# A change to a kernel

A Trainium2 kernel in raw Bass. Each change is traced through the code before it is run; then its result is given, and at the end why.

## The inputs

From the reference program:

~~~python
kernel_name = 'mk_adj_ffn_d1_adj_r2_b9e5c7'
_drawn_inputs = setup_inputs
def setup_inputs(seed: int=0):
    np.random.seed(seed)
    _w = jnp.asarray
    def _rec_inputs():
        import jax
        import jax.numpy as jnp
        _gk = jax.random.key(seed)
        x = -0.0002928 + 1 * jax.random.normal(jax.random.fold_in(_gk, 1), (2048, 512), jnp.float32)
        _a = jax.random.bernoulli(jax.random.fold_in(_gk, 2), 0.00390625, (2048, 2048))
        _a = jnp.logical_or(_a, jnp.swapaxes(_a, -1, -2))
        _a = jnp.logical_or(_a, jnp.eye(2048, dtype=bool))
        _af = _a.astype(jnp.float32)
        adj = _af
        return (x, adj)
    x, adj = _rec_inputs()
    def _L0_gnn_setup():
        import jax, jax.numpy as jnp
        import numpy as np
        N = 2048
        D_IN = 512
        H = 16
        DH = D_IN // H
        ALPHA = 0.2
        MASK_VAL = -65500.0
        key = jax.random.key(seed)
        ks = jax.random.split(key, 7)
        x = jax.random.normal(ks[0], (N, D_IN), dtype=jnp.float32)
        adj = jax.random.randint(ks[1], (N, N), 0, 2).astype(jnp.float32)
        s = 1.0 / np.sqrt(D_IN)
        W_seq = jax.random.normal(ks[2], (D_IN, D_IN), dtype=jnp.float32) * s
        a1 = jax.random.normal(ks[3], (DH,), dtype=jnp.float32) / np.sqrt(DH)
        a2 = jax.random.normal(ks[4], (DH,), dtype=jnp.float32) / np.sqrt(DH)
        W_out = jax.random.normal(ks[5], (D_IN, D_IN), dtype=jnp.float32) * s
        b_out = jax.random.normal(ks[6], (D_IN,), dtype=jnp.float32) * 0.01
        return {'x': x, 'adj': adj, 'W_seq': W_seq, 'a1': a1, 'a2': a2, 'W_out': W_out, 'b_out': b_out}
    _L0_gnn_all = _L0_gnn_setup()
    _L0_gnn_in = {k: v for k, v in _L0_gnn_all.items() if k in ('W_seq', 'a1', 'a2', 'W_out', 'b_out')}
    del _L0_gnn_all
    def _L0_ffn_setup():
        import jax, jax.numpy as jnp
        import numpy as np
        key = jax.random.key(seed)
        ks = jax.random.split(key, 6)
        B, S, D, F, E = (4, 1024, 512, 2048, 4)
        sd = 1.0 / np.sqrt(D)
        sf = 1.0 / np.sqrt(F)
        return {'x': jax.random.normal(ks[0], (B, S, D), jnp.float32), 'router_w': jax.random.normal(ks[1], (D, E), jnp.float32) * sd, 'w1': jax.random.normal(ks[2], (E, D, F), jnp.float32) * sd, 'b1': jnp.zeros((E, F), jnp.float32), 'w2': jax.random.normal(ks[3], (E, F, D), jnp.float32) * sf, 'b2': jnp.zeros((E, D), jnp.float32)}
    _L0_ffn_all = _L0_ffn_setup()
    _L0_ffn_in = {k: v for k, v in _L0_ffn_all.items() if k in ('router_w', 'w1', 'b1', 'w2', 'b2')}
    del _L0_ffn_all
    return {'x': x, 'adj': adj, 'L0_gnn_W_seq': _L0_gnn_in['W_seq'], 'L0_gnn_a1': _L0_gnn_in['a1'], 'L0_gnn_a2': _L0_gnn_in['a2'], 'L0_gnn_W_out': _L0_gnn_in['W_out'], 'L0_gnn_b_out': _L0_gnn_in['b_out'], 'L0_ffn_router_w': _L0_ffn_in['router_w'], 'L0_ffn_w1': _L0_ffn_in['w1'], 'L0_ffn_b1': _L0_ffn_in['b1'], 'L0_ffn_w2': _L0_ffn_in['w2'], 'L0_ffn_b2': _L0_ffn_in['b2']}
def setup_inputs(seed=0):
    import zlib
    import numpy as np
    out = dict(_drawn_inputs(seed))
    spreads = {'L0_ffn_b1': (0.0, 0.471), 'L0_ffn_b2': (0.0, 0.313)}
    factors = {}
    for name, (base, spread) in spreads.items():
        noise = np.random.default_rng([zlib.crc32(name.encode()), seed]).standard_normal(out[name].shape)
        drawn = base * np.exp(spread * noise) if base else spread * noise
        out[name] = jnp.asarray(drawn.astype(out[name].dtype))
    for name, factor in factors.items():
        out[name] = (out[name] * factor).astype(out[name].dtype)
    return out
~~~

## The kernel

This version passes the check below. Parts that the changes do not touch are left out, as marked.

~~~python
import concourse.bass as bass
from concourse import mybir
from contextlib import ExitStack
def gat_moe_kernel(nc, x, adj, w_seq, a1, a2, w_out, b_out, router_w, w1, b1, w2, b2, out):
    fp32, fp16, bf16, i32 = mybir.dt.float32, mybir.dt.float16, mybir.dt.bfloat16, mybir.dt.int32
    fp8, u8, i8 = mybir.dt.float8e4, mybir.dt.uint8, mybir.dt.int8
    MINUS_ONE_FP8 = 184.0
    SEVEN_BITS = 127.0
    ALU = mybir.AluOpType
    ACT = mybir.ActivationFunctionType
    X = mybir.AxisListType.X
    ds = bass.ds
    P = 128
    N, D = x.shape
    DH = a1.shape[0]
    H = D // DH
    NT = N // P
    KC = D // P
    C = DH + 1
# ... lines 20 to 25 left out
    SCALE = 256.0
    UNSCALE = 1.0 / (SCALE * SCALE)
# ... lines 28 to 36 left out
    STEPS_ACT = NT - len(ON_DVE)
    LOGITS_AT = 5
# ... lines 39 to 44 stand in the diff
    FQ = 4
    SLOTS_MOE = (N + E * (SLOT - 1)) // SLOT
    CH = 2 * KC
    W = D + 2
    FRONT = (SLOTS_MOE + 1) // 2
    HALF = KC * F
    WHOLE = 4 * HALF
# ... lines 52 to 56 left out
    with ctx:
        at = [16512]
        def sb(name, shape, dt, offset=None):
            size = {fp32: 4, i32: 4, fp16: 2, bf16: 2, u8: 1, i8: 1}[dt]
            for n in shape[1:]:
                size *= n
            if offset is None:
                offset = at[0]
                at[0] += (size + 31) // 32 * 32
            return nc.alloc_sbuf_tensor_at(name, shape, dt, offset=offset)
# ... lines 67 to 69 left out
        ones = sb("ones", [P, P], fp32)
        eps_col = sb("eps_col", [P, 1], fp32)
        rw = sb("rw", [P, KC, E], fp32)
        rw_sum = sb("rw_sum", [P, E], fp32)
# ... lines 74 to 77 left out
        slot_low = sb("slot_low", [P, E, N // SLOT], fp32)
        per_token = sb("per_token", [P, NT], fp32)
# ... lines 80 to 85 stand in the diff
        gate_hl = sb("gate_hl", [P, NT, 2], fp16)
        b1_all = sb("b1_all", [P, E * FC], fp32)
        eps1 = sb("eps1", [P, 1], fp32)
        factors_region = at[0]
# ... lines 90 to 96 left out
        at[0] = 27360
# ... lines 98 to 102 left out
        vext_region = w0_region + 4 * WHOLE
# ... lines 104 to 112 left out
        at[0] = vext_region
        vext = sb("vext", [P, NT, H, C], fp32)
# ... lines 115 to 117 left out
        at[0] = bd_region
# ... lines 119 to 138 left out
        at[0] = gr_region
# ... lines 140 to 148 left out
        assert at[0] <= stage_region
        wprod_t = sb("wprod", [P, 2, KC, D], fp32, offset=vext_region)
        wprod = [wprod_t[:, i, :, :] for i in range(2)]
        at[0] = wo_f_region
# ... lines 153 to 159 stand in the diff
        px = [sb(f"px{b}", [P, D], fp32) for b in range(2)]
        assert at[0] == wo_f_region + 4 * KC * D
        at[0] = bd_region + WHOLE
        hn = [sb(f"hn{b}", [P, D], fp32) for b in range(2)]
        h_hl = [sb(f"h_hl{b}", [P, 2, D], fp16) for b in range(2)]
        z = [sb(f"z{b}", [P, D], fp32) for b in range(2)]
        zneg = [sb(f"zneg{b}", [P, D], fp32) for b in range(2)]
        ez = [sb(f"ez{b}", [P, D], fp32) for b in range(2)]
# ... lines 168 to 173 stand in the diff
        from_token = sb("from_token", [P, SLOTS_MOE], i32)
        to_token = sb("to_token", [P, SLOTS_MOE], i32)
        row_gate = sb("row_gate", [P, SLOTS_MOE], fp32)
        pad_row = sb("pad_row", [P, SLOTS_MOE], fp32)
        expert_of = sb("expert_of", [P, SLOTS_MOE], i32)
        ready_of = sb("ready_of", [P, SLOTS_MOE], i32)
# ... lines 180 to 186 stand in the diff
        sooner = sb("sooner", [P, E - 1, E - 1], fp32)
        place = sb("place", [P, E - 1], fp32)
        nth = sb("nth", [P, E - 1, E - 1], fp32)
        what = sb("what", [P, 4, E - 1], fp32)
        picked = sb("picked", [P, 4, E - 1, E - 1], fp32)
# ... lines 192 to 197 stand in the diff
        stage = [sb(f"stage{b}", [P, F], fp32) for b in range(2)]
        at[0] = routing_region
# ... lines 200 to 203 left out
        before = sb("before", [P, NT, E], fp32)
# ... lines 205 to 221 left out
        wall = sb("wall", [P, 2 * WHOLE], fp16, offset=w0_region)
        w0_hi_lo = [[wall[:, (2 * i + k) * HALF:(2 * i + k + 1) * HALF].rearrange("p (c f) -> p c f", f=F) for k in range(2)] for i in range(2)]
        at[0] = vext_region
        xg = [sb(f"xg{b}", [P, W], fp32) for b in range(3)]
# ... lines 226 to 231 left out
        b2_all = sb("b2_all", [P, E, D], fp32)
        lo_hot = sb("lo_hot", [P, NT, P], fp16)
# ... lines 234 to 236 left out
        psum = ctx.enter_context(nc.psum_tensor("psum", [P, 8, 512], fp32))
        bank = [psum[:, i, :] for i in range(8)]
        sums = psum[:, :, :].rearrange("p a (b c) -> p (a b) c", b=2)
        wsp = nc.dram_tensor("wsp", [E, 4, P, HALF], fp16, kind="Internal").ap()
        x1_dram = nc.dram_tensor("x1_dram", [N, W], fp32, kind="Internal").ap()
        s1_dram = nc.dram_tensor("s1_dram", [H, N], fp32, kind="Internal").ap()
        def sem(name):
            return ctx.enter_context(nc.semaphore(name))
        passed = sem("passed")
        consts, consts0 = sem("consts"), sem("consts0")
        x_loaded = [sem(f"x_loaded{b}") for b in range(2)]
        adj_loaded = [sem(f"adj_loaded{b}") for b in range(2)]
        wq_loaded, wo_loaded, a_loaded, bo_loaded = sem("wq_loaded"), sem("wo_loaded"), sem("a_loaded"), sem("bo_loaded")
        wprod_done = sem("wprod_done")
        wprep = sem("wprep")
        whi_done = sem("whi_done")
        wlo_done = sem("wlo_done")
# ... lines 254 to 265 left out
        step_ready, g_ready, g_used = sem("step_ready"), sem("g_ready"), sem("g_used")
        group_done, group_read, on_dve = sem("group_done"), sem("group_read"), sem("on_dve")
# ... lines 268 to 274 stand in the diff
        bn2_done, mv2_done, x1tr_done, x1T_done, logit_mm, srw_mm = (sem(n) for n in ("bn2_done", "mv2_done", "x1tr_done", "x1T_done", "logit_mm", "srw_mm"))
        route, route_mm, route_act, plan = sem("route"), sem("route_mm"), sem("route_act"), sem("plan")
        hot, hot_mm, rows_known, tables = sem("hot"), sem("hot_mm"), sem("rows_known"), sem("tables")
        stage_loaded = [sem(f"stage_loaded{b}") for b in range(2)]
        w1_ready, w2_ready, slot_w1, slot_w2 = sem("w1_ready"), sem("w2_ready"), sem("slot_w1"), sem("slot_w2")
# ... lines 280 to 285 left out
        def at_least(eng, s, n):
            if not isinstance(n, int) or n > 0:
                eng.wait_ge(s, n)
# ... lines 289 to 291 left out
        def chain(eng, s, ins, n):
            ins.then_inc(s, 1)
            eng.wait_ge(s, n)
# ... lines 295 to 300 left out
        def pipeline(eng, first, steady, ebbing, end, body):
            def turn(i, b, k):
                def tile(lag):
                    if isinstance(i, int):
                        t = i + lag
                        return (t, t % 2, t // 2) if 0 <= t < NT else None
                    return i + lag, (b + lag) % 2, k + (b + lag) // 2
                return tile
            for i in range(first, steady):
                body(i, turn(i, i % 2, i // 2))
            if steady < ebbing:
                with eng.Fori(steady // 2, ebbing // 2) as k:
                    for b in range(2):
                        body(None, turn(2 * k + b, b, k))
            for i in range(ebbing, end):
                body(i, turn(i, i % 2, i // 2))
        FIRST_STAGE = (-2, 4, NT - 2, NT + 1)
        LAST_STAGE = (-1, NT + 5, NT + 5, NT + 5)
# ... lines 319 to 324 stand in the diff
        @block.sync
        def _(sp):
            def load_tile(t, b):
                at_least(sp, xs_done, t - 1)
                sp.dma_start(x_in[b][:, :], x_t[:, ds(t, 1), :]).then_inc(x_loaded[b], 16)
                at_least(sp, cast_done, t - 1)
                sp.dma_start(adj_in[b][:, :], adj_t[:, ds(t, 1), :]).then_inc(adj_loaded[b], 16)
            sp.dma_start(x_in[0][:, :], x_t[:, 0, :]).then_inc(x_loaded[0], 16)
            sp.dma_start(wf[:, :, :], w_seq.rearrange("(c p) n -> p c n", p=P)).then_inc(wq_loaded, 16)
            sp.dma_start(aw[:, 0, :], a1.partition_broadcast(P)).then_inc(a_loaded, 16)
            sp.dma_start(aw[:, 1, :], a2.partition_broadcast(P)).then_inc(a_loaded, 16)
            sp.dma_start(adj_in[0][:, :], adj_t[:, 0, :]).then_inc(adj_loaded[0], 16)
            load_tile(1, 1)
            sp.dma_start(rw[:, :, :], router_w.rearrange("(c p) e -> p c e", p=P)).then_inc(rw_loaded, 16)
# ... lines 339 to 345 left out
            def load_row(h):
                if h >= 2:
                    sp.wait_ge(g_ready, NT * (h - 1))
                sp.dma_start(s1row[h % 2][:, :], s1_dram[h, :].partition_broadcast(P)).then_inc(s1_loaded[h % 2], 16)
# ... lines 350 to 354 left out
            def load_pre(g):
                c = g % CH
                sp.dma_start(stage[g % 2][:, :] if c < KC else stage[g % 2][:, :].rearrange("p (q d) -> p q d", d=D),
                             weights_in(1 + g // CH, c)).then_inc(pre_loaded[g % 2], 16)
            def store_pre(g):
                e, c = 1 + g // CH, g % CH
                sp.wait_ge(pre_lo, g + 1)
                for k in range(2):
                    sp.dma_start(wsp[e, 2 * (c // KC) + k, :, (c % KC) * F:(c % KC + 1) * F], pre_hl[g % 2][:, k, :]).then_inc(pre_stored[g % 2], 16)
# ... lines 364 to 368 left out
            for h in range(H):
# ... lines 370 to 372 left out
                        load_pre(g + 2)
# ... lines 374 to 381 stand in the diff
                             weights_in(0, c)).then_inc(stage_loaded[c % 2], 16)
            def store_chunk(c):
                sp.wait_ge(w_lo_done, c + 1)
                for k in range(2):
                    sp.dma_start(wsp[0, 2 * (c // KC) + k, :, (c % KC) * F:(c % KC + 1) * F], w0_hi_lo[c // KC][k][:, c % KC, :]).then_inc(e0_stored, 16)
# ... lines 387 to 427 stand in the diff
                sp.wait_ge(w2_ready, 32 * (r + 1))
                e = sp.value_load(reload_i[0:1, r:r + 1], min_val=0, max_val=E - 1)
                home = sp.value_load(reload_i[0:1, E - 1 + r:E + r], min_val=0, max_val=WHOLE)
                used = sp.value_load(reload_i[0:1, 2 * (E - 1) + r:2 * (E - 1) + r + 1], min_val=1, max_val=SLOTS_MOE)
                read = sp.value_load(reload_i[0:1, 3 * (E - 1) + r:3 * (E - 1) + r + 1], min_val=FQ, max_val=FQ * SLOTS_MOE)
                for i, (over, n, ready) in enumerate(((up_mm, read, w1_ready), (down_mm, used, w2_ready))):
                    wait_apart(sp, over, n)
                    if r == 0 and i == 0:
                        sp.wait_ge(e0_stored, 32 * CH)
                    for k in range(2):
                        sp.dma_start(wall[:, ds(home + (2 * i + k) * HALF, HALF)], wsp[ds(e, 1), 2 * i + k, :, :].rearrange("a p f -> p (a f)")).then_inc(ready, 16)
            sp.wait_ge(w1_ready, 32 * E)
            sp.wait_ge(w2_ready, 32 * E)
        @block.gpsimd
        def _(pool):
            pool.memset(ones[:, :], 1.0).then_inc(consts0, 1)
            pool.memset(eps_col[:, :], EPS / (SCALE * SCALE)).then_inc(consts0, 1)
# ... lines 445 to 451 stand in the diff
            pool.iota(row_no[:, :], pattern=[[P, 1]], base=N + 1, channel_multiplier=1, allow_small_or_imprecise_dtypes=True).then_inc(consts, 1)
            pool.iota(iota16[:, :], pattern=[[1, P]], base=0, channel_multiplier=0, allow_small_or_imprecise_dtypes=True).then_inc(consts, 1)
            two_ends = list_no[:, :].rearrange("p (k b) -> p k b", b=2)
            pool.iota(two_ends[:, :, 0], pattern=[[1, FRONT]], base=0, channel_multiplier=0, allow_small_or_imprecise_dtypes=True).then_inc(consts, 1)
            pool.iota(two_ends[:, :, 1], pattern=[[-1, FRONT]], base=SLOTS_MOE - 1, channel_multiplier=0, allow_small_or_imprecise_dtypes=True).then_inc(consts, 1)
            pool.iota(slot_no[:, :], pattern=[[1, SLOTS_MOE]], base=0, channel_multiplier=0, allow_small_or_imprecise_dtypes=True).then_inc(consts, 1)
            pool.iota(slot_low[:, :, :], pattern=[[0, E], [SLOT, N // SLOT]], base=0, channel_multiplier=0, allow_small_or_imprecise_dtypes=True).then_inc(consts, 1)
            pool.wait_ge(consts, 8)
            pool.memset(slot_low[:, :, 0:1], -1.0).then_inc(consts, 1)
            for m in (ident16, identb, identf):
                pool.affine_select(out=m[:, :], in_=ones[:, :], compare_op=ALU.is_equal, fill=0.0,
                                   base=0, pattern=[[-1, P]], channel_multiplier=1).then_inc(consts, 1)
# ... lines 464 to 466 left out
            with nc.allow_non_contiguous_dma(reason="one bias per partition, once"):
# ... lines 468 to 483 stand in the diff
            def load_rows(t):
                at_least(pool, row_done, t - 2)
                pool.wait_ge(next_from, t + 1)
                pool.indirect_dma_start(out=xg[t % 3][:, :], out_offset=None, in_=x1_dram,
                                        in_offset=bass.IndirectOffsetOnAxis(ap=from_now[t % 3][:, 0:1], axis=0)).then_inc(xg_loaded[t % 3], 16)
            def await_weights(t):
                ready = pool.value_load(ready_of[0:1, t:t + 1], min_val=32, max_val=32 * E)
                wait_apart(pool, w1_ready, ready)
# ... lines 492 to 497 left out
            for t in range(SLOTS_MOE):
# ... lines 499 to 506 left out
                pool.indirect_dma_start(out=out, out_offset=bass.IndirectOffsetOnAxis(ap=to_now[t % 2][:, 0:1], axis=0),
                                        in_=y_sb[t % 2][:, :], in_offset=None).then_inc(out_stored[t % 2], 16)
# ... lines 509 to 511 left out
        def _(act):
# ... lines 513 to 518 left out
            def first_stage(i, tile):
# ... lines 520 to 522 left out
                if tile(1):
                    t, b, k = tile(1)
                    act.wait_ge(mv_done, t + 1)
                    act.activation(std[b][:, :], mv[b][:, 1:2], ACT.Sqrt, bias=eps_col[:, :],
                                   scale=1.0 / (SCALE * SCALE)).then_inc(std_done, 1)
# ... lines 528 to 543 left out
                if tile(-1):
                    t, b, k = tile(-1)
                    act.wait_ge(proj_done, t + 1)
                    act.activation(vext[:, ds(t, 1), :, 0:DH].rearrange("p a h d -> p (a h) d"), bank[2 + b].rearrange("p (h d) -> p h d", d=DH),
                                   ACT.Copy, scale=UNSCALE).then_inc(vals_done, 1)
# ... lines 549 to 551 left out
            act.activation(fac_d[:, :, :], sy[:, :, :], ACT.Exp, scale=ALPHA).then_inc(factors_act, 1)
            act.activation(fac_r[:, :, :], sr[:, :, :], ACT.Exp).then_inc(factors_act, 1)
            def split_hi(g):
                act.wait_ge(pre_loaded[g % 2], 16 * (g // 2 + 1))
                at_least(act, pre_stored[g % 2], 32 * (g // 2))
                act.activation(pre_hl[g % 2][:, 0, :], stage[g % 2][:, :], ACT.Copy, scale=SCALE).then_inc(pre_hi, 1)
            for h in range(H):
                act.wait_ge(s1_loaded[h % 2], 16 * (h // 2 + 1))
                for j in range(NT):
# ... lines 561 to 565 left out
                    act.activation(gm[j][:, :], s1row[h % 2][:, :], ACT.Relu, bias=steep_bias[:, j, h:h + 1], scale=STEEP).then_inc(step_ready, 1)
            def chunk_hi(c):
                act.wait_ge(stage_loaded[c % 2], 16 * (c // 2 + 1))
                dst = w0_hi_lo[c // KC][0][:, c % KC, :]
                act.activation(dst, stage[c % 2][:, :], ACT.Copy, scale=SCALE).then_inc(w_hi_done, 1)
# ... lines 571 to 580 stand in the diff
                    at_least(act, logit_mm, t - 1)
                    act.activation(x1T[b][:, :, :].rearrange("p c q -> p (c q)"), bank[4 + b], ACT.Copy).then_inc(x1T_done, 1)
                if tile(0):
                    t, b, k = tile(0)
                    act.wait_ge(htr_done, t + 1)
                    at_least(act, out_mm, t - 1)
# ... lines 587 to 598 stand in the diff
                    at_least(act, htr_done, t - 1)
                    act.activation(h_hl[b][:, 0, :], hn[b][:, :], ACT.Copy, scale=SCALE).then_inc(h_hi_done, 1)
            pipeline(act, *LAST_STAGE, last_stage)
            act.wait_ge(mv2_done, NT)
# ... lines 603 to 609 stand in the diff
                act.activation(xg_hl[:, 0, :], xn[:, :], ACT.Copy, scale=SCALE).then_inc(xg_hi_done, 1)
            def rows_T(t):
                act.wait_ge(xgtr_done, t + 1)
                at_least(act, up_mm, FQ * (t - 1))
# ... lines 614 to 620 stand in the diff
                e = act.value_load(expert_of[0:1, t:t + 1], min_val=0, max_val=E - 1)
                b1_now = b1_all[:, ds(e * FC, FC)]
                for f in range(FC):
# ... lines 624 to 627 left out
                    act.activation(hid[g % 2][:, q, :], bank[g][:, q * P:(q + 1) * P], ACT.Gelu_apprx_tanh, bias=b1_now[:, f:f + 1], scale=UNSCALE).then_inc(gelu_done, 1)
# ... lines 629 to 633 left out
        def _(dve):
            pass
            def weights():
# ... lines 637 to 639 left out
                for i in range(2):
# ... lines 641 to 644 left out
                    dve.tensor_reduce(wa[:, :, i * H:(i + 1) * H], wprod[i].rearrange("p c (h d) -> p c h d", d=DH), X, ALU.add).then_inc(wprep, 1)
                dve.wait_ge(consts, 12)
# ... lines 647 to 752 left out
            def split_lo(g):
                dve.wait_ge(pre_hi, g + 1)
                at_least(dve, pre_stored[g % 2], 32 * (g // 2))
                dve.scalar_tensor_tensor(pre_hl[g % 2][:, 1, :], stage[g % 2][:, :], SCALE, pre_hl[g % 2][:, 0, :], ALU.mult, ALU.subtract).then_inc(pre_lo, 1)
            def head(h, first, last):
# ... lines 758 to 760 left out
                for j in range(NT):
                    if j in PRE_AT and PRE_AT.index(j) < len(PRE_OF[h]):
                        split_lo(PRE_OF[h][PRE_AT.index(j)])
                    if j in ON_DVE:
                        if not first:
                            dve.wait_ge(g_used, NT * (h - 1) + j + 1)
                        dve.tensor_scalar(gm[j][:, :], s1row[hh][:, :], neg_s2[:, j, h:h + 1], SEVEN_BITS, ALU.is_gt, ALU.mult).then_inc(on_dve, 1)
                        dve.wait_ge(on_dve, len(ON_DVE) * h + ON_DVE.index(j) + 1)
# ... lines 769 to 771 left out
                    step = gm[j].bitcast(i32)
                    dve.tensor_tensor(step[:, :], step[:, :], adj8[:, j, :].bitcast(i32), ALU.bitwise_and).then_inc(g_ready, 1)
# ... lines 774 to 781 left out
            for k in range(BD_STEPS):
# ... lines 783 to 788 stand in the diff
                combine(H - 1, k)
            def chunk_lo(c):
                dve.wait_ge(w_hi_done, c + 1)
                hi, lo = (w0_hi_lo[c // KC][k][:, c % KC, :] for k in range(2))
                dve.scalar_tensor_tensor(lo, stage[c % 2][:, :], SCALE, hi, ALU.mult, ALU.subtract).then_inc(w_lo_done, 1)
            def last_stage(i, tile):
                if tile(0):
# ... lines 796 to 814 stand in the diff
                    at_least(dve, x1tr_done, t - 2)
                    dve.scalar_tensor_tensor(x1_now[t % 3][:, :], z[b][:, :], -1.0, px[b][:, :], ALU.add, ALU.add).then_inc(x1_done, 1)
                    dve.wait_ge(x1_done, t + 1)
# ... lines 818 to 831 stand in the diff
            def free_step(ins):
                steps_done[0] += 1
                ins.then_inc(route, 1)
            def await_steps():
                dve.wait_ge(route, steps_done[0])
            def over_e(a):
# ... lines 838 to 846 stand in the diff
            step(dve.reciprocal(mv2[:, :, 1:2], std2[:, :].rearrange("p (t a) -> p t a", a=1)))
            dve.wait_ge(logit_mm, NT)
            step(dve.tensor_tensor(raw[:, :, :], bank[6][:, 0:NT * E].rearrange("p (t e) -> p t e", e=E), shift[:, :, :], ALU.subtract))
            step(dve.tensor_tensor(logit[:, :, :], raw[:, :, :], mv2[:, :, 1:2].to_broadcast([P, NT, E]), ALU.mult))
# ... lines 851 to 885 left out
            step(dve.scalar_tensor_tensor(upto[:, :, :], over_t(first_slot[:, :]), float(SLOT), upto[:, :, :], ALU.mult, ALU.add))
            step(dve.tensor_tensor(upto[:, :, :], upto[:, :, :], onehot[:, :, :], ALU.mult))
            step(dve.reduce_sum(total[:, :], upto[:, :, :], X))
            step(dve.tensor_scalar(row_i[:, :], total[:, :], -1.0, None, ALU.add))
# ... lines 890 to 902 stand in the diff
            def rows_step(ins):
                n_rows[0] += 1
                chain(dve, rows_known, ins, n_rows[0])
            rows = bank[0][:, 0:SLOTS_MOE]
# ... lines 907 to 911 left out
            def name_to(t):
                at_least(dve, out_stored[t % 2], 16 * (t // 2))
# ... lines 914 to 920 stand in the diff
            rows_step(dve.tensor_reduce(row_gate[:, :], bank[1][:, 0:2 * SLOTS_MOE].rearrange("p (v s) -> p s v", v=2), X, ALU.add))
# ... lines 922 to 931 left out
            def rows_xn(t):
                dve.wait_ge(xg_loaded[t % 3], 16 * (t // 3 + 1))
                at_least(dve, xg_lo_done, t)
                dve.tensor_scalar(xn[:, :], xg[t % 3][:, 0:D], xg[t % 3][:, D:D + 1], xg[t % 3][:, D + 1:W], ALU.subtract, ALU.mult).then_inc(xn_done, 1)
            def rows_lo(t):
                dve.wait_ge(xg_hi_done, t + 1)
                dve.scalar_tensor_tensor(xg_hl[:, 1, :], xn[:, :], SCALE, xg_hl[:, 0, :], ALU.mult, ALU.subtract).then_inc(xg_lo_done, 1)
            def finish_rows(t, e):
                b = t % 2
                if t == 0:
                    dve.wait_ge(b2_loaded, 16)
                dve.wait_ge(down_mm, t + 1)
                at_least(dve, out_stored[b], 16 * (t // 2))
                dve.scalar_tensor_tensor(y_sb[b][:, :], bank[4 + b], 1.0 / (SCALE * HSCALE), b2_all[:, ds(e, 1), :].rearrange("p a d -> p (a d)"), ALU.mult, ALU.add).then_inc(y_done, 1)
                dve.wait_ge(y_done, t + 1)
                dve.scalar_tensor_tensor(y_sb[b][:, :], y_sb[b][:, :], row_gate[:, t:t + 1], xg[t % 3][:, 0:D], ALU.mult, ALU.add).then_inc(row_done, 1)
            ends = last_slot[:, 0:E - 1]
            plan_step(dve.tensor_tensor(past[:, :, :], list_no[:, 0:SLOTS_MOE].rearrange("p (s a) -> p s a", a=1).to_broadcast([P, SLOTS_MOE, E - 1]),
                                        over_s(ends), ALU.is_ge))
            plan_step(dve.reduce_sum(slot_f[:, :], past[:, :, :], X))
# ... lines 952 to 958 stand in the diff
            plan_step(dve.scalar_tensor_tensor(turned[:, :], ends, -2.0, turned[:, :], ALU.mult, ALU.add))
            plan_step(dve.tensor_scalar(until[:, :], turned[:, :], float(2 * SLOTS_MOE), None, ALU.add))
            plan_step(dve.tensor_tensor(what[:, 0, :], slot_no[:, 0:E - 1], at_front[:, :], ALU.add))
            plan_step(dve.tensor_scalar(what[:, 1, :], at_front[:, :], -float(WHOLE), float(WHOLE), ALU.mult, ALU.add))
# ... lines 963 to 967 left out
            plan_step(dve.tensor_tensor(picked[:, :, :, :], what[:, :, :].rearrange("p v (a k) -> p v a k", a=1).to_broadcast([P, 4, E - 1, E - 1]),
                                        nth[:, :, :].rearrange("p (a r) k -> p a r k", a=1).to_broadcast([P, 4, E - 1, E - 1]), ALU.mult))
            plan_step(dve.reduce_sum(reload_f[:, :].rearrange("p (v r) -> p v r", v=4), picked[:, :, :, :], X))
            dve.tensor_copy(reload_i[:, :], reload_f[:, :]).then_inc(tables, 1)
            plan_step(dve.tensor_tensor(used_f[:, :, :], slot_no[:, :].rearrange("p (s a) -> p s a", a=1).to_broadcast([P, SLOTS_MOE, E - 1]),
# ... lines 973 to 979 stand in the diff
                    name_from(t + 2)
                name_to(t)
                for g in range(FQ):
# ... lines 983 to 988 left out
                    dve.scalar_tensor_tensor(hidT[:, 1, g * FQ:(g + 1) * FQ, :], hid[g % 2][:, :, :], HSCALE, hidT[:, 0, g * FQ:(g + 1) * FQ, :], ALU.mult, ALU.subtract).then_inc(hid_lo, 1)
# ... lines 990 to 996 left out
        def _(pe):
            pe.wait_ge(consts, 12)
            terms = [(c, s, w) for c in range(KC) for s, w in ((0, 0), (0, 1), (1, 0))]
            ends = {0: dict(start=True, stop=False), len(terms) - 1: dict(start=False, stop=True)}
# ... lines 1001 to 1067 left out
            for h in range(H):
                head(h, h % 2, h == 0)
# ... lines 1070 to 1076 stand in the diff
                    t, b, k = tile(-4)
                    pe.wait_ge(x1_done, t + 1)
                    at_least(pe, x1T_done, t - 1)
                    for c in range(KC):
                        ins = pe.transpose(bank[4 + b][:, c * P:(c + 1) * P], x1_now[t % 3][:, c * P:(c + 1) * P], identf[:, :])
                    ins.then_inc(x1tr_done, 1)
                if tile(0):
                    t, b, k = tile(0)
                    pe.wait_ge(h_lo_done, t + 1)
                    at_least(pe, hT_done, t - 1)
                    dst = bank[b].bitcast(fp16)
                    for n in range(2 * KC):
                        ins = pe.transpose(dst[:, n * P:(n + 1) * P], h_hl[b][:, n // KC, (n % KC) * P:(n % KC + 1) * P], ident16[:, :])
                    ins.then_inc(htr_done, 1)
# ... lines 1091 to 1118 stand in the diff
            def row_transposes(t):
                pe.wait_ge(xg_lo_done, t + 1)
# ... lines 1121 to 1178 left out
~~~

## The check

Each version is built for the chip and then run in the instruction-level simulator with its race detector on. The run must end, and the outputs must be finite and agree with the reference within bounds. A version can fail by a data race, a semaphore race, a deadlock, NaN or inf, wrong values, a read of memory that it has not written, or a refusal by the build. The simulator fills memory that was never written with NaN and refuses most reads of bytes that still belong to an earlier tile.

## Change 1, to the kernel above

~~~diff
--- before.py
+++ after.py
@@ -39,6 +39,9 @@
     EXP_AT = LOGITS_AT + 8
     ONEHOT_AT = EXP_AT + 7
     ROUTE_STEPS = ONEHOT_AT + 21
+    CHUNK_TURN = (0, 1, 3, 5, 7, 9, 11, 13)
+    BIAS_TERMS = 3
+    BIAS_STEPS = 7
     E, F = b1.shape
     FC = F // P
     SLOT = P
@@ -80,6 +83,9 @@
         zero_t = sb("zero_t", [P, NT], fp32)
         after = sb("after", [P, P], fp32)
         iota16 = sb("iota16", [P, P], fp16)
+        scale_rows = sb("scale_rows", [P, P], fp16)
+        warm = sb("warm", [P, 1], fp32)
+        later = sb("later", [P, 2], fp32)
         list_no = sb("list_no", [P, 2 * FRONT], fp32)
         row_no = sb("row_no", [P, 1], fp32)
         gate = sb("gate", [P, NT], fp32)
@@ -153,7 +159,7 @@
         wo_f = sb("wo_f", [P, KC, D], fp32)
         wo_hi = sb("wo_hi", [P, KC, D], fp16)
         wo_lo = sb("wo_lo", [P, KC, D], fp16)
-        bo_bc = sb("bo_bc", [P, D], fp32)
+        bo_terms = sb("bo_terms", [P, D], fp16)
         tables_region = at[0]
         at[0] = wo_f_region
         hT = [sb(f"hT{b}", [P, 2, KC, P], fp16) for b in range(2)]
@@ -168,6 +174,13 @@
         x1_now = [sb(f"x1_now{b}", [P, D], fp32) for b in range(3)]
         x1T = [sb(f"x1T{b}", [P, KC, P], fp32) for b in range(2)]
         assert at[0] <= vext_region, (at[0], vext_region)
+        at[0] -= 8 * D * 2
+        bo_in = sb("bo_in", [P, D], fp32)
+        bo_up = sb("bo_up", [P, D], fp32)
+        bo_rest = sb("bo_rest", [P, D], fp32)
+        bo_hi = sb("bo_hi", [P, D], fp16)
+        bo_mid = sb("bo_mid", [P, D], fp16)
+        assert at[0] <= vext_region, (at[0], vext_region)
         at[0] = tables_region
         rden = [sb(f"rden{b}", [P, H], fp32) for b in range(2)]
         stats2 = sb("stats2", [P, NT, 6], fp32)
@@ -180,7 +193,7 @@
         row_i = sb("row_i", [P, NT], i32)
         lo_i = sb("lo_i", [P, NT], i32)
         hi_i = sb("hi_i", [P, NT], i32)
-        lo_16 = sb("lo_16", [P, NT], fp16)
+        lo_f = sb("lo_f", [P, NT], fp32)
         at_front = sb("at_front", [P, E - 1], fp32)
         turned = sb("turned", [P, E - 1], fp32)
         until = sb("until", [P, E - 1], fp32)
@@ -192,6 +205,7 @@
         reload_f = sb("reload_f", [P, 4 * (E - 1)], fp32)
         reload_i = sb("reload_i", [P, 4 * (E - 1)], i32)
         from_now = [sb(f"from_now{b}", [P, 1], i32) for b in range(3)]
+        from_first = sb("from_first", [P, 1], i32)
         to_now = [sb(f"to_now{b}", [P, 1], i32) for b in range(2)]
         assert at[0] <= stage_region, at[0]
         at[0] = stage_region
@@ -268,7 +282,8 @@
         comb, comb_done = sem("comb"), sem("comb_done")
         px_loaded = [sem(f"px_loaded{b}") for b in range(2)]
         rden_done, hn_done, h_hi_done, h_lo_done, htr_done, hT_done = (sem(n) for n in ("rden_done", "hn_done", "h_hi_done", "h_lo_done", "htr_done", "hT_done"))
-        out_mm, z_done, zneg_done, ez_done, elu_done, x1_done = (sem(n) for n in ("out_mm", "z_done", "zneg_done", "ez_done", "elu_done", "x1_done"))
+        out_mm, zneg_done, ez_done, elu_done, x1_done = (sem(n) for n in ("out_mm", "zneg_done", "ez_done", "elu_done", "x1_done"))
+        bo_step, tried, first_row = sem("bo_step"), sem("tried"), sem("first_row")
         rw_loaded, b1_loaded, b2_loaded = sem("rw_loaded"), sem("b1_loaded"), sem("b2_loaded")
         x1_stored = [sem(f"x1_stored{b}") for b in range(3)]
         e0_stored, stats_stored = sem("e0_stored"), sem("stats_stored")
@@ -319,6 +334,8 @@
         def multiply_weights(eng, i):
             return eng.tensor_tensor(wprod[i].rearrange("p c (h d) -> p (c h) d", d=DH), wf[:, :, :].rearrange("p c (h d) -> p (c h) d", d=DH),
                                      aw[:, i:i + 1, :].to_broadcast([P, KC * H, DH]), ALU.mult)
+        def out_bank(t):
+            return bank[(2, 3, 7)[t % 3]]
         def tile_group(a, g):
             return a[:, g * GT:(g + 1) * GT, :]
         block = ctx.enter_context(nc.Block())
@@ -374,8 +391,7 @@
                 if h + 2 < H:
                     load_row(h + 2)
             sp.dma_start(wo_f[:, :, :], w_out.rearrange("(c p) n -> p c n", p=P)).then_inc(wo_loaded, 16)
-            sp.dma_start(bo_bc[:, :], b_out.partition_broadcast(P)).then_inc(bo_loaded, 16)
-            sp.wait_ge(comb_done, H)
+            sp.dma_start(bo_in[0:BIAS_TERMS, :], b_out.partition_broadcast(BIAS_TERMS)).then_inc(bo_loaded, 16)
             def load_chunk(c):
                 at_least(sp, w_lo_done, c - 1)
                 sp.dma_start(stage[c % 2][:, :] if c < KC else stage[c % 2][:, :].rearrange("p (q d) -> p q d", d=D),
@@ -387,41 +403,36 @@
             def store_x1(t):
                 sp.wait_ge(x1_done, t + 1)
                 sp.dma_start(x1_t[:, t, 0:D], x1_now[t % 3][:, :]).then_inc(x1_stored[t % 3], 16)
+            load_chunk(0)
+            load_chunk(1)
             sp.wait_ge(wlo_done, 3)
             for b in range(2):
                 sp.wait_ge(pre_stored[b], 32 * (PRE // 2))
+            sp.wait_ge(comb_done, H)
             for t in range(2):
                 sp.dma_start(px[t][:, :], x_t[:, t, :]).then_inc(px_loaded[t], 16)
-            for c in range(3):
-                load_chunk(c)
             for t in range(2, NT):
                 sp.wait_ge(x1_done, t - 1)
                 sp.dma_start(px[t % 2][:, :], x_t[:, t, :]).then_inc(px_loaded[t % 2], 16)
                 store_x1(t - 2)
-                if t + 1 < KC + 2:
-                    load_chunk(t + 1)
-                elif t < NT - 2:
-                    if t - (KC + 1) < KC:
-                        store_chunk(t - (KC + 1))
+                for c in range(CH):
+                    if max(CHUNK_TURN[c] + 1, 2) == t:
+                        if c + 2 < CH:
+                            load_chunk(c + 2)
+                        store_chunk(c)
+                if t in (9, 11):
+                    k = (t - 9) // 2
+                    sp.dma_start(wall[:, WHOLE + k * HALF:WHOLE + (k + 1) * HALF], wsp[E - 1, k, :, :]).then_inc(w1_ready, 16)
             for t in range(NT - 2, NT):
                 store_x1(t)
-            load_chunk(KC + 2)
             sp.wait_ge(route, LOGITS_AT - 2)
             with nc.allow_non_contiguous_dma(reason="two numbers a row, once"):
                 sp.dma_start(x1_t[:, :, D:W], mv2[:, :, :]).then_inc(stats_stored, 16)
-            sp.dma_start(b2_all[:, :, :], b2.rearrange("e d -> (e d)").partition_broadcast(P)).then_inc(b2_loaded, 16)
-            for b in range(3):
-                sp.wait_ge(x1_stored[b], 16 * ((NT + 2 - b) // 3))
-            sp.wait_ge(stats_stored, 16)
-            load_chunk(KC + 3)
             for b in range(2):
                 sp.wait_ge(xg_loaded[b], 16)
-            for k in range(2):
-                sp.dma_start(wall[:, WHOLE + k * HALF:WHOLE + (k + 1) * HALF], wsp[E - 1, k, :, :]).then_inc(w1_ready, 16)
+            sp.dma_start(b2_all[:, :, :], b2.rearrange("e d -> (e d)").partition_broadcast(P)).then_inc(b2_loaded, 16)
             for k in range(2):
                 sp.dma_start(wall[:, WHOLE + (2 + k) * HALF:WHOLE + (3 + k) * HALF], wsp[E - 1, 2 + k, :, :]).then_inc(w2_ready, 16)
-            for c in range(KC, CH):
-                store_chunk(c)
             sp.wait_ge(tables, 3)
             for r in range(E - 1):
                 sp.wait_ge(w1_ready, 32 * (r + 1))
@@ -445,7 +456,8 @@
             pool.memset(eps1[:, :], EPS).then_inc(consts0, 1)
             pool.memset(after[:, :], 0.0).then_inc(consts0, 1)
             pool.memset(zero_t[:, :], 0.0).then_inc(consts0, 1)
-            pool.wait_ge(consts0, 5)
+            pool.memset(scale_rows[:, :], SCALE).then_inc(consts0, 1)
+            pool.wait_ge(consts0, 6)
             pool.affine_select(out=after[:, :], in_=after[:, :], compare_op=ALU.is_ge, fill=-1.0,
                                base=0, pattern=[[1, P]], channel_multiplier=-1).then_inc(consts, 1)
             pool.iota(token_no[:, :], pattern=[[P, NT]], base=1, channel_multiplier=1, allow_small_or_imprecise_dtypes=True).then_inc(consts, 1)
@@ -468,16 +480,11 @@
                 pool.dma_start(b1_all[:, :].rearrange("p (e c) -> p e c", e=E), b1.rearrange("e (c p) -> p e c", p=P)).then_inc(b1_loaded, 16)
             pool.wait_ge(wprep, 4)
             pool.memset(vext[:, :, :, DH:C], 1.0).then_inc(ones_col, 1)
-            pool.wait_ge(comb_done, H)
-            def last_stage(i, tile):
-                if tile(1):
-                    t, b, k = tile(1)
-                    at_least(pool, h_hi_done, t - 1)
-                    pool.wait_ge(rden_done, t + 1)
-                    pool.tensor_tensor(hn[b][:, :].rearrange("p (h d) -> p h d", d=DH),
-                                       vext[:, ds(t, 1), :, 0:DH].rearrange("p a h d -> p (a h) d"),
-                                       rden[b][:, :].rearrange("p (h a) -> p h a", a=1).to_broadcast([P, H, DH]), ALU.mult).then_inc(hn_done, 1)
-            pipeline(pool, *LAST_STAGE, last_stage)
+            pool.wait_ge(first_row, 1)
+            pool.wait_ge(hn_done, NT)
+            pool.indirect_dma_start(out=xg[2][:, 0:D], out_offset=None, in_=x,
+                                    in_offset=bass.IndirectOffsetOnAxis(ap=from_first[:, 0:1], axis=0)).then_inc(tried, 16)
+            pool.wait_ge(tried, 16)
             for b in range(3):
                 pool.wait_ge(x1_stored[b], 16 * ((NT + 2 - b) // 3))
             pool.wait_ge(stats_stored, 16)
@@ -571,10 +578,8 @@
             act.wait_ge(wo_loaded, 16)
             act.activation(wo_hi[:, :, :], wo_f[:, :, :], ACT.Copy, scale=SCALE).then_inc(whi_done, 1)
             def last_stage(i, tile):
-                if i is not None and 2 <= i < KC + 2:
-                    chunk_hi(i - 2)
-                if i is not None and NT + 1 <= i < NT + 3:
-                    chunk_hi(i - (NT + 1) + KC)
+                if i in CHUNK_TURN:
+                    chunk_hi(CHUNK_TURN.index(i))
                 if tile(-4):
                     t, b, k = tile(-4)
                     act.wait_ge(x1tr_done, t + 1)
@@ -587,12 +592,14 @@
                     act.activation(hT[b][:, :, :, :].rearrange("p a b c -> p (a b c)"), bank[b].bitcast(fp16), ACT.Copy).then_inc(hT_done, 1)
                 if tile(-2):
                     t, b, k = tile(-2)
-                    act.wait_ge(z_done, t + 1)
+                    act.wait_ge(out_mm, t + 1)
                     at_least(act, ez_done, t - 1)
-                    act.activation(zneg[b][:, :], z[b][:, :], ACT.Relu, scale=-1.0).then_inc(zneg_done, 1)
+                    act.activation(zneg[b][:, :], out_bank(t), ACT.Relu, bias=ones[:, 0:1], scale=-UNSCALE).then_inc(zneg_done, 1)
                     act.wait_ge(zneg_done, t + 1)
                     at_least(act, elu_done, t - 1)
                     act.activation(ez[b][:, :], zneg[b][:, :], ACT.Exp, scale=-1.0).then_inc(ez_done, 1)
+                    if t == NT - 1:
+                        act.activation(warm[:, :], eps1[:, :], ACT.Sqrt)
                 if tile(1):
                     t, b, k = tile(1)
                     act.wait_ge(hn_done, t + 1)
@@ -603,7 +610,6 @@
             act.activation(std2[:, :].rearrange("p (t a) -> p t a", a=1), mv2[:, :, 1:2], ACT.Sqrt, bias=eps1[:, :]).then_inc(route_act, 1)
             act.wait_ge(route, EXP_AT)
             act.activation(expd[:, :, :], ctx_l[:, :, :], ACT.Exp).then_inc(route_act, 1)
-            chunk_hi(KC + 2)
             def rows_hi(t):
                 act.wait_ge(xn_done, t + 1)
                 at_least(act, xgtr_done, t)
@@ -614,7 +620,6 @@
                 act.activation(xgT[t % 2][:, :, :, :].rearrange("p a c q -> p (a c q)"), bank[6 + t % 2].bitcast(fp16), ACT.Copy).then_inc(xgT_done, 1)
             rows_hi(0)
             rows_T(0)
-            chunk_hi(KC + 3)
             act.wait_ge(tables, 1)
             act.wait_ge(b1_loaded, 16)
             for t in range(SLOTS_MOE):
@@ -783,6 +788,21 @@
                 make_bd(0, 0, k)
             for h in range(H):
                 head(h, h == 0, h == H - 1)
+            dve.wait_ge(whi_done, 3)
+            dve.scalar_tensor_tensor(wo_lo[:, :, :], wo_f[:, :, :], SCALE, wo_hi[:, :, :], ALU.mult, ALU.subtract).then_inc(wlo_done, 1)
+            def bias_terms():
+                def rows(a):
+                    return a[0:BIAS_TERMS, :]
+                dve.wait_ge(consts, 12)
+                dve.wait_ge(bo_loaded, 16)
+                for k in range(2):
+                    dve.tensor_scalar(later[:, k:k + 1], row_no[:, :], N + 1.5 + k, None, ALU.is_gt).then_inc(bo_step, 1)
+                chain(dve, bo_step, dve.tensor_scalar(rows(bo_up), rows(bo_in), SCALE, SCALE, ALU.mult, ALU.add), 3)
+                chain(dve, bo_step, dve.tensor_copy(rows(bo_hi), rows(bo_up)), 4)
+                chain(dve, bo_step, dve.scalar_tensor_tensor(rows(bo_rest), rows(bo_hi), later[0:BIAS_TERMS, 0:1], rows(bo_up), ALU.mult, ALU.subtract), 5)
+                chain(dve, bo_step, dve.tensor_copy(rows(bo_mid), rows(bo_rest)), 6)
+                dve.scalar_tensor_tensor(rows(bo_terms), rows(bo_mid), later[0:BIAS_TERMS, 1:2], rows(bo_rest), ALU.mult, ALU.subtract).then_inc(bo_step, 1)
+            bias_terms()
             for g in range(GROUPS):
                 read_group(H - 1, g)
             for k in range(2):
@@ -796,19 +816,17 @@
                     t, b, k = tile(0)
                     dve.wait_ge(h_hi_done, t + 1)
                     dve.scalar_tensor_tensor(h_hl[b][:, 1, :], hn[b][:, :], SCALE, h_hl[b][:, 0, :], ALU.mult, ALU.subtract).then_inc(h_lo_done, 1)
-                if tile(-2):
-                    t, b, k = tile(-2)
-                    at_least(dve, x1_done, t - 1)
-                    dve.wait_ge(out_mm, t + 1)
-                    dve.scalar_tensor_tensor(z[b][:, :], bank[2 + b], UNSCALE, bo_bc[:, :], ALU.mult, ALU.add).then_inc(z_done, 1)
                 if tile(1):
                     t, b, k = tile(1)
-                    at_least(dve, hn_done, t - 1)
                     dve.reciprocal(rden[b][:, :], vext[:, ds(t, 1), :, DH:C].rearrange("p a h c -> p (a h c)")).then_inc(rden_done, 1)
+                    dve.wait_ge(rden_done, t + 1)
+                    dve.tensor_tensor(hn[b][:, :].rearrange("p (h d) -> p h d", d=DH),
+                                      vext[:, ds(t, 1), :, 0:DH].rearrange("p a h d -> p (a h) d"),
+                                      rden[b][:, :].rearrange("p (h a) -> p h a", a=1).to_broadcast([P, H, DH]), ALU.mult).then_inc(hn_done, 1)
                 if tile(-3):
                     t, b, k = tile(-3)
                     dve.wait_ge(ez_done, t + 1)
-                    dve.scalar_tensor_tensor(z[b][:, :], z[b][:, :], 0.0, ez[b][:, :], ALU.max, ALU.add).then_inc(elu_done, 1)
+                    dve.scalar_tensor_tensor(z[b][:, :], out_bank(t), UNSCALE, ez[b][:, :], ALU.mult, ALU.max).then_inc(elu_done, 1)
                     dve.wait_ge(elu_done, t + 1)
                     dve.wait_ge(px_loaded[b], 16 * (k + 1))
                     at_least(dve, x1_stored[t % 3], 16 * (t // 3))
@@ -818,14 +836,14 @@
                     dve.bn_stats(stats2[:, ds(t, 1), :].rearrange("p a d -> p (a d)"), x1_now[t % 3][:, :]).then_inc(bn2_done, 1)
                     dve.wait_ge(bn2_done, t + 1)
                     dve.bn_aggr(mv2[:, t, :], stats2[:, t, :]).then_inc(mv2_done, 1)
-                if i is not None and 2 <= i < KC + 2:
-                    chunk_lo(i - 2)
-            dve.wait_ge(whi_done, 3)
-            dve.scalar_tensor_tensor(wo_lo[:, :, :], wo_f[:, :, :], SCALE, wo_hi[:, :, :], ALU.mult, ALU.subtract).then_inc(wlo_done, 1)
+                if i in CHUNK_TURN:
+                    chunk_lo(CHUNK_TURN.index(i))
             dve.wait_ge(comb_done, H)
-            dve.wait_ge(bo_loaded, 16)
+            dve.tensor_scalar(from_first[:, :], row_no[:, :], -float(N + 1), None, ALU.add).then_inc(first_row, 1)
+            dve.wait_ge(srw_mm, 1)
+            dve.tensor_copy(rw_sum[:, :], bank[6][:, NT * E:(NT + 1) * E]).then_inc(route, 1)
             pipeline(dve, *LAST_STAGE, last_stage)
-            steps_done = [0]
+            steps_done = [1]
             def step(ins):
                 steps_done[0] += 1
                 chain(dve, route, ins, steps_done[0])
@@ -838,9 +856,6 @@
                 return a.rearrange("p (t a) -> p t a", a=1).to_broadcast([P, NT, E])
             def over_t(a):
                 return a.rearrange("p (a e) -> p a e", a=1).to_broadcast([P, NT, E])
-            dve.wait_ge(srw_mm, 1)
-            step(dve.tensor_copy(rw_sum[:, :], bank[7][:, 0:E]))
-            chunk_lo(KC)
             dve.wait_ge(mv2_done, NT)
             step(dve.tensor_tensor(shift[:, :, :], mv2[:, :, 0:1].to_broadcast([P, NT, E]), over_t(rw_sum[:, :]), ALU.mult))
             dve.wait_ge(route_act, 1)
@@ -890,13 +905,13 @@
             free_step(dve.tensor_scalar(lo_i[:, :], row_i[:, :], P - 1, None, ALU.bitwise_and))
             free_step(dve.tensor_scalar(hi_i[:, :], row_i[:, :], 7, None, ALU.logical_shift_right))
             await_steps()
-            free_step(dve.tensor_copy(lo_16[:, :], lo_i[:, :]))
+            free_step(dve.tensor_copy(lo_f[:, :], lo_i[:, :]))
             step(dve.tensor_tensor(eq_slot[:, :, :], list_no[:, 0:SLOTS_MOE].rearrange("p (a s) -> p a s", a=1).to_broadcast([P, NT, SLOTS_MOE]),
                                    hi_i[:, :].rearrange("p (t a) -> p t a", a=1).to_broadcast([P, NT, SLOTS_MOE]), ALU.is_equal))
             assert steps_done[0] == ROUTE_STEPS, steps_done
-            dve.tensor_tensor(lo_hot[:, :, :], iota16[:, :].rearrange("p (a q) -> p a q", a=1).to_broadcast([P, NT, P]),
-                              lo_16[:, :].rearrange("p (t a) -> p t a", a=1).to_broadcast([P, NT, P]), ALU.is_equal).then_inc(hot, 1)
             dve.tensor_tensor(hi_tok[:, :, :], eq_slot[:, :, :], token_no[:, :].rearrange("p (t a) -> p t a", a=1).to_broadcast([P, NT, SLOTS_MOE]), ALU.mult).then_inc(hot, 1)
+            for t in range(NT):
+                dve.tensor_scalar(lo_hot[:, t, :], iota16[:, :], lo_f[:, t:t + 1], None, ALU.is_equal).then_inc(hot, 1)
             dve.tensor_tensor(hi_gate[:, :, :, :], eq_slot[:, :, :].rearrange("p t (a s) -> p t a s", a=1).to_broadcast([P, NT, 2, SLOTS_MOE]),
                               gate_hl[:, :, :].rearrange("p t (v a) -> p t v a", a=1).to_broadcast([P, NT, 2, SLOTS_MOE]), ALU.mult).then_inc(hot, 1)
             n_rows = [0]
@@ -914,7 +929,6 @@
                 dve.tensor_copy(to_now[t % 2][:, :], to_token[:, t:t + 1]).then_inc(next_to, 1)
             name_from(0)
             name_from(1)
-            chunk_lo(KC + 1)
             rows_step(dve.tensor_scalar(pad_row[:, :], rows, 0.0, row_no[:, 0:1], ALU.is_equal, ALU.mult))
             rows_step(dve.scalar_tensor_tensor(to_token[:, :], rows, -1.0, pad_row[:, :], ALU.add, ALU.add))
             dve.wait_ge(hot_mm, 2)
@@ -952,7 +966,6 @@
             dve.tensor_copy(expert_of[:, :], slot_f[:, :]).then_inc(tables, 1)
             rows_xn(0)
             rows_lo(0)
-            chunk_lo(KC + 2)
             plan_step(dve.tensor_scalar(at_front[:, :], ends, float(FRONT), None, ALU.is_le))
             plan_step(dve.tensor_scalar(turned[:, :], ends, 4.0, -float(2 * SLOTS_MOE + 1), ALU.mult, ALU.add))
             plan_step(dve.tensor_tensor(turned[:, :], turned[:, :], at_front[:, :], ALU.mult))
@@ -973,7 +986,6 @@
                                         over_s(until[:, :]), ALU.is_gt))
             plan_step(dve.reduce_sum(need_f[:, :], used_f[:, :, :], X))
             dve.tensor_scalar(ready_of[:, :], need_f[:, :], 32.0, 32.0, ALU.mult, ALU.add).then_inc(tables, 1)
-            chunk_lo(KC + 3)
             for t in range(SLOTS_MOE):
                 e = dve.value_load(expert_of[0:1, t:t + 1], min_val=0, max_val=E - 1)
                 if t + 2 < SLOTS_MOE:
@@ -1070,7 +1082,7 @@
             pe.wait_ge(rw_loaded, 16)
             pe.wait_ge(group_read, GROUPS * H)
             for c in range(KC):
-                ins = pe.matmul(bank[7][:, 0:E], ones[:, :], rw[:, c, :], start=(c == 0), stop=(c == KC - 1))
+                ins = pe.matmul(bank[6][:, NT * E:(NT + 1) * E], ones[:, :], rw[:, c, :], start=(c == 0), stop=(c == KC - 1))
             ins.then_inc(srw_mm, 1)
             def last_stage(i, tile):
                 if tile(-4):
@@ -1091,28 +1103,34 @@
                 if tile(-1):
                     t, b, k = tile(-1)
                     pe.wait_ge(hT_done, t + 1)
-                    at_least(pe, z_done, t - 1)
+                    at_least(pe, elu_done, t - 2)
+                    pe.matmul(out_bank(t), scale_rows[0:BIAS_TERMS, :], bo_terms[0:BIAS_TERMS, :], start=True, stop=False)
                     for n, (c, s, w) in enumerate(terms):
-                        ins = pe.matmul(bank[2 + b], hT[b][:, s, c, :], (wo_hi, wo_lo)[w][:, c, :], **ends.get(n, dict(start=False, stop=False)))
+                        ins = pe.matmul(out_bank(t), hT[b][:, s, c, :], (wo_hi, wo_lo)[w][:, c, :], start=False, stop=(n == len(terms) - 1))
                     ins.then_inc(out_mm, 1)
                 if tile(-5):
                     t, b, k = tile(-5)
                     pe.wait_ge(x1T_done, t + 1)
+                    if t == 0:
+                        pe.wait_ge(route, 1)
                     for c in range(KC):
                         ins = pe.matmul(bank[6][:, ds(t * E, E)], x1T[b][:, c, :], rw[:, c, :], start=(c == 0), stop=(c == KC - 1))
                     ins.then_inc(logit_mm, 1)
             pe.wait_ge(wlo_done, 3)
+            pe.wait_ge(bo_step, BIAS_STEPS)
             pipeline(pe, *LAST_STAGE, last_stage)
             for i, (src, known) in enumerate(((logit, LOGITS_AT), (onehot, ONEHOT_AT))):
                 pe.wait_ge(route, known)
                 flat = src[:, :, :].rearrange("p t e -> p (t e)")
                 pe.matmul(bank[2 * i][:, 0:NT * E], after[:, :], flat, start=True, stop=True)
                 pe.matmul(bank[2 * i + 1][:, 0:NT * E], ones[:, :], flat, start=True, stop=True).then_inc(route_mm, 1)
-            pe.wait_ge(hot, 2)
+            pe.wait_ge(hot, 1 + NT // 2)
             for t in range(NT):
+                if t == NT // 2:
+                    pe.wait_ge(hot, 1 + NT)
                 ins = pe.matmul(bank[0][:, 0:SLOTS_MOE], lo_hot[:, t, :], hi_tok[:, t, :], start=(t == 0), stop=(t == NT - 1))
             ins.then_inc(hot_mm, 1)
-            pe.wait_ge(hot, 3)
+            pe.wait_ge(hot, 2 + NT)
             for t in range(NT):
                 ins = pe.matmul(bank[1][:, 0:2 * SLOTS_MOE], lo_hot[:, t, :], hi_gate[:, t, :, :].rearrange("p v s -> p (v s)"), start=(t == 0), stop=(t == NT - 1))
             ins.then_inc(hot_mm, 1)
~~~

### Trace

1. The hunks in order.
- Constants: `CHUNK_TURN`, `BIAS_TERMS`=3, `BIAS_STEPS`=7.
- Constant region: adds `scale_rows`, `warm`, `later`, 256+32+32 bytes.
- `bo_bc` (fp32) becomes `bo_terms` (fp16). `bo_in`, `bo_up`, `bo_rest`, `bo_hi`, `bo_mid` overlay the tail of the last-stage buffers.
- Tables: `lo_16` becomes `lo_f`; `from_first` is new.
- Semaphores: `z_done` goes; `bo_step`, `tried`, `first_row` come.
- `out_bank(t)`: banks 2, 3, 7.
- sync: the bias load now goes to `bo_in`; chunk loads and early `wall` loads are rescheduled.
- gpsimd: `hn` leaves; a trial gather into `xg[2]` arrives.
- scalar: chunk turns, Relu from PSUM, a warm Sqrt.
- vector: bias terms, `hn`, new ELU, early `rw_sum`, per-tile `lo_hot`.
- tensor: row sums of rw in bank 6, bias matmul, new `hot` counts.

2. Bias values. `row_no` is N+1+p, so `later[:,0]` is 1 for p≥1 and `later[:,1]` for p≥2. With u=256(b+1): `bo_rest` is -u in row 0 and hi-u in rows 1 and 2. `bo_terms` row 0 is 0·mid+u, cast to fp16 hi; row 1 is u-hi cast to m; row 2 is m'-rest with m'=-m, which is (u-hi)-m. The rows sum to u. Times `scale_rows`=256 gives 65536(b+1), the scale of the product (256·256).

3. ELU. The bank holds 65536(v+1). Relu with scale `-UNSCALE` and bias 1 gives relu(-v); Exp gives exp(min(v,0)). `ALU.mult, ALU.max` gives max(v+1, exp(min(v,0))): v+1 for v≥0, exp(v) for v<0. The unchanged `-1.0 ... ALU.add` then yields ELU plus px. Values agree.

4. `bo_step` counts: two unwaited `later` writes (1, 2), then chains 3, 4, 5, 6, and the last write 7. `later` is first read after the wait for 3. The tensor engine waits `BIAS_STEPS`=7. `scale_rows` is under `consts0`, whose 6 is awaited before any `consts` increment, and the tensor engine waits `consts` 12.

5. Does the overlay collide? The step back is 8·512·2=8192 bytes; the five buffers take 3·2048+2·1024=8192, so they lie on `x1_now[1]`, `x1_now[2]` and both `x1T`. `x1_now[1]` is written after all bias ops on the same engine with waits through 6; `x1T` follows `x1tr_done`, which follows the tensor engine's wait for 7. Do head-phase tenants of those bytes still live when the `bo_in` DMA is issued, ahead of `comb_done`? The lines that allocate from `bd_region` are left out; no printed line shows a conflict.

6. Could vector's earlier `wait_ge(whi_done, 3)` deadlock? Scalar signals it after its head loop and `wo_loaded`. Vector's last `head` has already consumed that head's steps, so scalar's loop has ended; sync's loads need no `read_group(H-1)`. No cycle appears.

7. `load_chunk(0)` and `(1)` now precede the `pre_stored` waits. Is `stage` still being read? Every `store_pre(g)` waits `pre_lo` g+1 on sync before its stores, and those stores must have been issued in the loop for the later `pre_stored` waits to be met. So both stage slots are free.

8. `chunk_hi(0)` no longer gets `comb_done` through its load. At i=-1 scalar waits `hn_done` 1, and vector makes it after `dve.wait_ge(comb_done, H)`; the chunk comes at i=0. Ordered.

9. Chunk schedule. Sync at t=2 waits `x1_done` 1 (vector turn 3), then loads chunks 2 and 3. Scalar blocks at turn 3 start on chunk 2; vector's turn 3 needs `h_hi_done` 4 and `ez_done` 1, both from scalar's turn 2, and `tile(-3)` comes before `chunk_lo(2)`. It proceeds. Middle: chunk 4 is used at 7, loaded at t=4 (`x1_done` 3, vector turn 5). Last: chunk 7 is used at 13, loaded at t=10 (turn 11), and stored at t=14. All eight stores are issued, giving `e0_stored` 256.

10. Early `wall` loads at t=9 and 11 cover 32768 bytes from WHOLE. If `bd_region` begins at that half of `wall`, as its use with `+ WHOLE` suggests, they end where `hn` starts. Sync has waited `comb_done` H and all `pre_stored`, so the source in `wsp[E-1]` is complete. Whether a left-out routing buffer sits there is not printed. The k=2,3 loads still follow `xg_loaded`, whose gathers follow all x1 stores and the logits.

11. `hn` on vector lost `at_least(pool, h_hi_done, t - 1)`. In turn i, `tile(0)` waits `h_hi_done` i+1 before `tile(1)` writes `hn[(i+1)%2]`, last read by scalar for i-1. Vector's own read is covered too, since scalar waits `htr_done` i before it makes that `h_hi_done` i+1, and the tensor engine signals `htr_done` i only after `h_lo_done` i; `rden` reuse follows `hn(i)` through that same wait. `rden_done` t+1 covers the new read-after-write.

12. PSUM. `out_bank(t)` is rewritten after `elu_done` t-2, that is, tile t-3, whose Relu preceded its elu through `ez_done`. Scalar on t+1, vector on t and the tensor engine on t+2 sit in three banks. The Trainium skill's PSUM page makes any two engines on one bank and quadrant a collision; bank 6 is the other suspect. `rw_sum` is copied after `srw_mm`, and the first logits wait `route` 1, so the read ends first. Each later `start` clears bits only after the preceding group there has finished.

13. Reads of `rw_sum` by `shift`: the step count starts at 1, so LOGITS_AT and ROUTE_STEPS stay aligned. The copy is ordered by the tensor engine's `route` wait, then a later `out_mm`, `ez_done` and vector's wait on it.

14. Trial gather. `from_first` is p, in range. It writes `xg[2]` over `vext` after `hn_done` NT, the last `vext` read; gpsimd waits `tried` 16 before `load_rows(2)` rewrites it.

15. `hot`: `hi_tok` 1, `lo_hot` tiles 2 to 17, `hi_gate` 18. Waits 9, 17 and 18 match. `lo_f` is fp32 and finished by the following `step`.

16. `bo_terms` is narrower, so tables start 1024 bytes lower, inside bytes the bias held before; the tables grow by some 64 bytes. The constants grow by 320 below 27360; that total cannot be formed from the printed lines.

17. Weighing: arithmetic, counts and orders close. The riskiest new access is the `bo_in` DMA ahead of `comb_done`; its readers close through `bo_loaded`, but its earlier tenants are unprinted. The printed bank reuse closes through `at_least(pe, elu_done, t - 2)`. The forecast is a pass, with a data race in the overlay as the leading alternative.

Verdict before the run: it passes the check (chance of passing: 76 in 100).

### Result

The version passed the check. It also gave the right result on a Trainium2 chip.

## Why change 1 passed

A near version failed with a data race:

~~~text
PsumBankConflict: PSUM bank conflict (core 0): DVE READ(psum) and the earlier PE WRITE(psum) both use PSUM bank 6, partitions 0-31, and nothing orders them: the earlier instruction is PE instruction #13713 and engine DVE is only synchronized with PE instructions through #13693.
Prior Instruction I-21320 :  PE Matmult out=[dt.float32@psum_set+3128:[[4096, 128], [1, 4]]] in=[dt.float32@rw_54_set+12:[[16, 128], [1, 4]], dt.float32@x1T0_171_set+384:[[512, 128], [1, 128]]] start_tensor_calc=False stop_tensor_calc=True tile_size=(128, 128) tile_position=(0, 0)  update:S[logit_mm]++1
[cut]
~~~

From that version to this one:

~~~diff
--- before.py
+++ after.py
@@ -841,6 +841,8 @@
             dve.wait_ge(comb_done, H)
             dve.tensor_scalar(from_first[:, :], row_no[:, :], -float(N + 1), None, ALU.add).then_inc(first_row, 1)
+            dve.wait_ge(srw_mm, 1)
+            dve.tensor_copy(rw_sum[:, :], bank[6][:, NT * E:(NT + 1) * E]).then_inc(route, 1)
             pipeline(dve, *LAST_STAGE, last_stage)
-            steps_done = [0]
+            steps_done = [1]
             def step(ins):
                 steps_done[0] += 1
@@ -855,6 +857,4 @@
             def over_t(a):
                 return a.rearrange("p (a e) -> p a e", a=1).to_broadcast([P, NT, E])
-            dve.wait_ge(srw_mm, 1)
-            step(dve.tensor_copy(rw_sum[:, :], bank[6][:, NT * E:(NT + 1) * E]))
             dve.wait_ge(mv2_done, NT)
             step(dve.tensor_tensor(shift[:, :, :], mv2[:, :, 0:1].to_broadcast([P, NT, E]), over_t(rw_sum[:, :]), ALU.mult))
@@ -1112,4 +1112,6 @@
                     t, b, k = tile(-5)
                     pe.wait_ge(x1T_done, t + 1)
+                    if t == 0:
+                        pe.wait_ge(route, 1)
                     for c in range(KC):
                         ins = pe.matmul(bank[6][:, ds(t * E, E)], x1T[b][:, c, :], rw[:, c, :], start=(c == 0), stop=(c == KC - 1))
~~~

The rule comes from the message and the Trainium skill's PSUM page: two engines using one bank and quadrant must be ordered, even at disjoint columns.

Because `out_bank` now takes bank 7, the sums of `rw` moved to bank 6, columns 64 to 67, beside the logits in columns 0 to 63. In the near version the copy to `rw_sum` came after the pipeline, behind `dve.wait_ge(srw_mm, 1)` alone. That orders it after the sums but not against the last logit matmuls, which the pipeline's own waits do not cover either.

The message names a PE write at 3128 = 6·512 + 56, that is tile 14 (56/4), with `update:S[logit_mm]++1`. DVE was synchronised only through #13693, before #13713. The message as printed does not name the DVE instruction, but only this copy fits: the other printed DVE read of bank 6 waits `logit_mm` NT, and the repair moves no other read.

Here the copy precedes `pipeline(dve, *LAST_STAGE, last_stage)` and increments `route`. On PE, `if t == 0:` guards `pe.wait_ge(route, 1)`, so no logit starts before the copy ends. `steps_done = [1]` keeps the later `route` counts right. No deadlock follows: `srw_mm` is signalled before PE's last stage. In the earlier kernel the sums sat in bank 7, which no printed last-stage line used.

The trace in hindsight. The forecast was right. Step 12 decided it: it names bank 6 as a suspect and closes it with the `srw_mm` wait, the copy, and PE's wait for `route` 1. The near version's failure confirms that this order is needed. Step 17 ranks the `bo_in` DMA as the riskiest access instead; the close call was bank 6.



Recounted: 8192 overlay bytes, `hot` waits 9, 17 and 18, `bo_step` 7, chunk 4 loaded at t=4, chunk 7 at t=10.

Steps 5, 10 and 16 rested partly on left-out lines, steps 6 and 7 on a partly printed head loop. The pass settles, for the check, the doubts over the earlier tenants under `bo_in`, the early `wall` loads, and the space.

To carry over. When a result moves into a PSUM bank that another group also writes, check that the reading engine is ordered against every matmul into that bank and quadrant, not only the one that produced its columns. A moved copy that increments a counted semaphore also needs the later counts checked.
